# A change to a kernel

A Trainium2 kernel in Tile for eight cores. Each change is traced through the code before it is run; then its result is given, and at the end why.

## The inputs

From the reference program:

~~~python
kernel_name = 'mk_seq_postln_d1_jaxref_r4_9e5422'
~~~

The reference program's inputs, by name, type and shape, before any split over the cores:

~~~text
L0_attn_x: bfloat16 [4, 1024, 512]
L0_attn_Wq_sem: bfloat16 [512, 512]
L0_attn_Wk_sem: bfloat16 [512, 128]
L0_attn_Wq_geo: bfloat16 [512, 512]
L0_attn_Wk_geo: bfloat16 [512, 128]
L0_attn_Wv: bfloat16 [512, 256]
L0_attn_Wo: bfloat16 [1024, 512]
L0_attn_logit_scale: bfloat16 [16]
L0_ffn_SU_ug: bfloat16 [512]
L0_ffn_SU_dp: bfloat16 [2048]
L0_ffn_Wscale_ug: bfloat16 [4096]
L0_ffn_Wscale_dp: bfloat16 [512]
L0_ffn_W_up: bfloat16 [2048, 512]
L0_ffn_W_gate: bfloat16 [2048, 512]
L0_ffn_W_down: bfloat16 [512, 2048]
~~~

## The kernel

This version passes the check below.

~~~python
import numpy as np
import ml_dtypes
import concourse.bass as bass
import concourse.tile as tile
from concourse import mybir
from contextlib import ExitStack
F32 = mybir.dt.float32
BF = mybir.dt.bfloat16
ACT = mybir.ActivationFunctionType
ALU = mybir.AluOpType
AX = mybir.AxisListType
ALL8 = ("core_a", "core_b", "hbm")
NEG = -1.0e9
def input_shard_spec():
    return {
        "L0_attn_x": (("core_a", "core_b"), None, None),
        "L0_ffn_W_up": (ALL8, None),
        "L0_ffn_W_gate": (ALL8, None),
        "L0_ffn_W_down": (ALL8, None),
        "L0_ffn_Wscale_dp": (ALL8,),
    }
def _bf(a):
    return np.ascontiguousarray(np.asarray(a, np.float32).astype(ml_dtypes.bfloat16))
C_ID, C_H, C_HN, C_DS, C_M4, C_M8, C_M2, C_VM, C_END = 0, 128, 256, 384, 400, 404, 412, 414, 478
T_C, T_K, T_QR, T_M, T_LM, T_END = 0, 432, 560, 1584, 1632, 2144
def _tables():
    t = {}
    inv = 1.0 / 10000.0 ** (np.arange(0, 32, 2, dtype=np.float64) / 32)
    h1 = np.array([[1.0]])
    for _ in range(7):
        h1 = np.block([[h1, h1], [h1, -h1]])
    p = np.arange(128)
    c = np.zeros((128, C_END))
    c[:, C_ID : C_ID + 128] = np.eye(128)
    c[:, C_H : C_H + 128] = h1
    c[:, C_HN : C_HN + 128] = -h1
    c[p, C_DS + p % 16] = 1
    c[p, C_M4 + p // 32] = 1
    c[p, C_M8 + p // 16] = 1
    c[p, C_M2 + p // 64] = 1
    for j in range(8):
        c[p, C_VM + 8 * j + (2 * j + p // 64) % 8] = 1
    t["const"] = _bf(c)
    tri = np.where(p[None, :] <= p[:, None], 0.0, NEG)
    tb, ab = [], []
    for h in range(2):
        rem = [384 * h + 128 * j for j in range(3)] + [384 * (1 - h) + 128 * j for j in range(3)]
        loc = [768 + 128 * h, 768 + 128 * (1 - h)]
        m = np.zeros((128, T_END))
        cw = np.zeros((128, 6, 2, 33))
        for j, base in enumerate(rem):
            a = (base + p)[:, None] * inv[None, :]
            for b in range(2):
                sl = slice(64 * b, 64 * b + 64)
                cw[sl, j, b, 0:16] = np.cos(a[sl]) / 64
                cw[sl, j, b, 16:32] = np.sin(a[sl]) / 64
                cw[sl, j, b, 32] = 1 / 64
        m[:, 0:396] = cw.reshape(128, 396)
        m[:, 428] = 1 / 256
        k = []
        for base in loc:
            a = (base + p)[:, None] * inv[None, :]
            cc, ss = np.cos(a), np.sin(a)
            k.append(np.concatenate([cc, cc, -ss, ss], 1))
        m[:, T_K : T_K + 128] = np.stack(k, 1).reshape(128, 128)
        own = np.concatenate([384 * h + np.arange(384), loc[0] + p])
        ang = own[None, :] * inv[p % 16][:, None]
        m[:, T_QR : T_QR + 512] = np.cos(ang)
        m[:, T_QR + 512 : T_QR + 1024] = np.sin(ang)
        blk_end = np.concatenate([[s + 63, s + 127] for s in rem])
        a_ = np.ones((128, 4))
        b_ = np.zeros((128, 2))
        mk = np.zeros((128, 4, 12))
        for j, base in enumerate(rem[:3] + loc[:1]):
            pos = base + p
            mk[:, j] = np.where(blk_end[None, :] <= pos[:, None], 0.0, NEG)
            none = pos < 63
            a_[none, j] = 0.0
            if j == 0:
                b_[none] = [1 / 268.0, 256 / 268.0]
        m[:, T_M : T_M + 48] = mk.reshape(128, 48)
        m[:, T_LM : T_LM + 512] = np.concatenate([tri, np.full((128, 128), NEG if h == 0 else 0.0)] * 2, 1)
        tb.append(m)
        ab.append(np.concatenate([a_, b_], 1))
    t["tab"] = _bf(np.stack(tb))
    t["abtab"] = np.ascontiguousarray(np.stack(ab).astype(np.float32))
    return t
def kernel(tc, ins, outs):
    nc = tc.nc
    out = outs[0]
    tabs = {k: nc.inline_tensor(v, name="tb_" + k) for k, v in _tables().items()}
    V, S, G, PE, SY = nc.vector, nc.scalar, nc.gpsimd, nc.tensor, nc.sync
    pid = SY.partition_id()
    half = SY.snap(pid % 2)
    x_in = ins["L0_attn_x"]
    with ExitStack() as es:
        cst = es.enter_context(tc.sbuf_pool(name="cst", bufs=1))
        wk2 = es.enter_context(tc.sbuf_pool(name="wk2", bufs=2))
        ovp = es.enter_context(tc.sbuf_pool(name="ovp", bufs=1))
        psf = es.enter_context(tc.psum_pool(name="psf", bufs=5))
        psl = es.enter_context(tc.psum_pool(name="psl", bufs=3))
        def ps():
            return psf.tile([128, 512], F32, name="f")
        def pl_():
            return psl.tile([128, 512], F32, name="l")
        def pt():
            return ps()[:].bitcast(BF)
        def ptl():
            return pl_()[:].bitcast(BF)
        K = 1024
        OFF = dict(
            oall=0, oall3a=24 * K, oall3b=28 * K, wqs=0, qg=8 * K, ra=12 * K, rb=14 * K, wqG=16 * K, wT=20 * K, wkg=24 * K, wks=25 * K, wv=26 * K, z=28 * K,
            hB=32 * K, om=36 * K, kgs=36 * K, t1=37 * K, t2=38 * K, hb0=32 * K, hb1=36 * K, bf0=32 * K, bf1=36 * K,
            hA=40 * K, wus=44 * K, wgs=46 * K, selS=48 * K, selG=49 * K, selA=50 * K,
        )
        def sb(shape, dt, name):
            if name in OFF:
                return ovp.tile(shape, dt, name=name, offset=OFF[name])
            return cst.tile(shape, dt, name=name)
        ET = mybir.EngineType
        es.enter_context(tc.manual_schedule(engines={ET.PE, ET.DVE, ET.Activation, ET.Pool}))
        const = sb([128, C_END], BF, "const")
        wus = sb([128, 2, 512], BF, "wus")
        wgs = sb([128, 2, 512], BF, "wgs")
        vec = sb([128, 16], BF, "vec")
        xa = sb([128, 8, 512], BF, "xa")
        xv = x_in[0]
        wkg = sb([128, 4, 128], BF, "wkg")
        wks = sb([128, 4, 128], BF, "wks")
        wv = sb([128, 4, 256], BF, "wv")
        tab = sb([128, T_END], BF, "tab")
        wqs = sb([128, 2, 4, 512], BF, "wqs")
        lsb = sb([128, 16], BF, "lsb")
        wds = sb([64, 16, 128], BF, "wds")
        abtab = sb([128, 6], F32, "abtab")
        wo = sb([128, 8, 512], BF, "wo")
        wsc = ins["L0_ffn_Wscale_ug"]
        def ldx(dst, start, n):
            SY.dma_start(out=dst, in_=xv[bass.ds(start, n * 128), :].rearrange("(j p) d -> p j d", p=128))
        def ldt(a, b):
            SY.dma_start(out=tab[:, a:b], in_=tabs["tab"][bass.ds(half, 1), :, a:b].rearrange("a p n -> p (a n)"))
        gpid = G.partition_id()
        def ldw(dst, nm):
            SY.dma_start(out=dst, in_=ins[nm][:, :].rearrange("(p c) n -> p c n", c=4))
        S.dma_start(out=const[:], in_=tabs["const"][:, :])
        ldx(xa[:, 0:3, :], half * 384, 3)
        ldx(xa[:, 3:4, :], half * 128 + 768, 1)
        ldw(wqs[:, 0], "L0_attn_Wq_sem")
        G.dma_start(out=lsb[:], in_=ins["L0_attn_logit_scale"][:].partition_broadcast(128))
        ldt(0, T_QR)
        ldx(xa[:, 4:7, :], half * (-384) + 384, 3)
        ldx(xa[:, 7:8, :], half * (-128) + 896, 1)
        for u in range(2):
            G.dma_start(
                out=vec[:, 2 * u : 2 * u + 2], in_=wsc[bass.ds(gpid * 256 + 2048 * u, 256)].rearrange("(t p) -> p t", p=128)
            )
        G.dma_start(out=vec[:, 4:6], in_=ins["L0_ffn_SU_dp"][bass.ds(gpid * 256, 256)].rearrange("(t p) -> p t", p=128))
        G.dma_start(out=vec[:, 6:10], in_=ins["L0_ffn_SU_ug"][:].rearrange("(t p) -> p t", p=128))
        ldw(wqs[:, 1], "L0_attn_Wq_geo")
        ldt(T_QR, T_LM)
        ldw(wkg[:], "L0_attn_Wk_geo")
        ldw(wks[:], "L0_attn_Wk_sem")
        ldw(wv[:], "L0_attn_Wv")
        SY.dma_start(out=wus[:], in_=ins["L0_ffn_W_up"][:, :].rearrange("(t p) n -> p t n", p=128))
        SY.dma_start(out=wgs[:], in_=ins["L0_ffn_W_gate"][:, :].rearrange("(t p) n -> p t n", p=128))
        SY.dma_start(out=wo[:], in_=ins["L0_attn_Wo"][:, :].rearrange("(c p) n -> p c n", p=128))
        SY.dma_start(out=abtab[:], in_=tabs["abtab"][bass.ds(half, 1), :, :].rearrange("a p n -> p (a n)"))
        ldt(T_LM, T_END)
        SY.dma_start(out=wds[:].rearrange("p a n -> p (a n)"), in_=ins["L0_ffn_W_down"][:, :])
        G.dma_start(out=vec[0:64, 10:11], in_=ins["L0_ffn_Wscale_dp"][:].rearrange("(t p) -> p t", p=64))
        warm = sb([128, 1], F32, "warm")
        V.memset(warm[:], 0.0)
        S.activation(out=warm[:], in_=warm[:], func=ACT.Exp)
        wz = sb([128, 512], BF, "wz")
        V.memset(wz[:], 0.0)
        kT = sb([128, 4, 2, 256], BF, "kT")
        selA = sb([128, 4, 64], BF, "selA")
        selB = sb([128, 2, 8, 64], BF, "selB")
        V.memset(selA[:], 0.0)
        V.memset(selB[:], 0.0)
        V.memset(kT[:], 0.0)
        p = ps()
        for _ in range(11):
            PE.matmul(p[:], wz[:, 0:128], wz[:], start=True, stop=True)
        ident, hp, hn = (const[:, a : a + 128] for a in (C_ID, C_H, C_HN))
        hm4, hm8, hm2 = const[:, C_M4 : C_M4 + 4], const[:, C_M8 : C_M8 + 8], const[:, C_M2 : C_M2 + 2]
        wug = [sb([128, 8, 1024], BF, f"wug{s}") for s in range(2)]
        wd = sb([128, 8, 1024], BF, "wd")
        ces = ExitStack()
        cc = ces.enter_context(
            tc.collective(replica_groups=[list(range(8))], shared_outs=[wug[0][:], wug[1][:], wd[:]], sems=3)
        )
        selS = sb([128, 4, 4, 32], BF, "selS")
        idg = ident.rearrange("p (g d) -> p g d", g=4)
        G.tensor_copy(selS[:], idg.unsqueeze(2).to_broadcast([128, 4, 4, 32]))
        selG = sb([128, 2, 2, 2, 4, 16], BF, "selG")
        for ch in range(2):
            for s in range(2):
                src = idg[:, 2 * ch : 2 * ch + 2, 16 * s : 16 * s + 16]
                G.tensor_copy(selG[:, ch, s], src.unsqueeze(2).to_broadcast([128, 2, 4, 16]))
        G.tensor_copy(selA[:, :, 0:32], idg)
        for s in range(2):
            G.tensor_copy(selB[:, s, :, 32 + 16 * s : 48 + 16 * s], ident.rearrange("p (h d) -> p h d", h=8))
        lsc = sb([128, 16], F32, "lsc")
        S.activation(out=lsc[:], in_=lsb[:], func=ACT.Exp)
        V.tensor_scalar(out=lsc[:], in0=lsc[:], scalar1=float(1.0 / np.sqrt(32.0)), scalar2=None, op0=ALU.mult)
        def head_scale(mask, n, name):
            tmp = sb([128, 16 // n, n], F32, name + "t")
            V.tensor_tensor(
                out=tmp[:],
                in0=lsc[:].rearrange("p (a n) -> p a n", n=n),
                in1=mask.unsqueeze(1).to_broadcast([128, 16 // n, n]),
                op=ALU.mult,
            )
            r = sb([128, 16 // n], F32, name)
            V.tensor_reduce(out=r[:], in_=tmp[:], axis=AX.X, op=ALU.add)
            return r
        sc4, sc8 = head_scale(hm4, 4, "sc4"), head_scale(hm8, 8, "sc8")
        xT = sb([128, 4, 5, 128], BF, "xT")
        def xpose(slot, tl, eng):
            p = ptl() if slot > 2 else pt()
            for c in range(4):
                PE.transpose(p[:, 128 * c : 128 * c + 128], xa[:, tl, c::4], ident)
            src = p[:, 0:512].rearrange("p (c t) -> p c t", c=4)
            if eng is V:
                V.tensor_copy(xT[:, :, slot, :], src)
            else:
                S.copy(xT[:, :, slot, :], src)
        xpose(0, 0, V)
        xpose(1, 1, S)
        xpose(2, 2, V)
        xpose(3, 3, S)
        xo = xT[:, :, 0:4, :].rearrange("p c t n -> p c (t n)")
        qS = sb([128, 4, 512], BF, "qS")
        for g in range(4):
            p = ps()
            for c in range(4):
                PE.matmul(p[:], wqs[:, 0, c, 128 * g : 128 * g + 128], xo[:, c], start=(c == 0), stop=(c == 3))
            S.activation(out=qS[:, g, :], in_=p[:], func=ACT.Copy, scale=sc4[:, g : g + 1])
        wkx = sb([128, 4, 4, 2, 16], BF, "wkx")
        wkg5 = wkg[:].rearrange("p c (g s d) -> p c g s d", g=4, s=2)
        G.tensor_scalar(out=wkx[:, :, :, 0], in0=wkg5[:, :, :, 1], scalar1=-1.0, scalar2=None, op0=ALU.mult)
        G.tensor_copy(wkx[:, :, :, 1], wkg5[:, :, :, 0])
        z = sb([128, 4, 432], BF, "z")
        for c in range(4):
            p = ps()
            for j in range(6):
                tl = j if j < 3 else j + 1
                PE.matmul(p[:, 66 * j : 66 * j + 66], xa[:, tl, c::4], tab[:, 66 * j : 66 * j + 66], start=True, stop=True)
            PE.matmul(p[:, 396:432], xa[:, 3, c::4], tab[:, 396:432], start=True, stop=False)
            PE.matmul(p[:, 396:432], xa[:, 7, c::4], tab[:, 396:432], start=False, stop=True)
            S.copy(z[:, c], p[:, 0:432])
        zb = z[:, :, 0:396].rearrange("p c (n k) -> p c n k", k=33)
        def zmean(c, n):
            return z[:, c, 32 : 32 + 33 * (n - 1) + 1 : 33]
        wqG = sb([128, 4, 2, 2, 8, 16], BF, "wqG")
        for ch in range(2):
            for s in range(2):
                V.tensor_copy(
                    wqG[:, :, ch, s],
                    wqs[:, 1, :, 256 * ch : 256 * ch + 256].rearrange("p c (h s d) -> p s c h d", h=8, s=2)[:, s],
                )
        qg = sb([128, 2, 2, 512], BF, "qg")
        qr = sb([128, 2, 2, 512], BF, "qr")
        ra = sb([128, 2, 512], BF, "ra")
        rb = sb([128, 2, 512], BF, "rb")
        cosb, sinb = tab[:, T_QR : T_QR + 512], tab[:, T_QR + 512 : T_QR + 1024]
        def q_geo(ch, s):
            p = ps()
            for c in range(4):
                PE.matmul(p[:], wqG[:, c, ch, s].rearrange("p h d -> p (h d)"), xo[:, c], start=(c == 0), stop=(c == 3))
            S.activation(out=qg[:, s, ch, :], in_=p[:], func=ACT.Copy, scale=sc8[:, ch : ch + 1])
        def rope_a(ch):
            G.tensor_tensor(out=qr[:, 0, ch], in0=qg[:, 0, ch], in1=cosb, op=ALU.mult)
            V.tensor_tensor(out=qr[:, 1, ch], in0=qg[:, 0, ch], in1=sinb, op=ALU.mult)
            V.tensor_tensor(out=rb[:, ch], in0=qg[:, 1, ch], in1=cosb, op=ALU.mult)
            V.tensor_tensor(out=ra[:, ch], in0=qg[:, 1, ch], in1=sinb, op=ALU.mult)
        def rope_b(ch):
            V.tensor_tensor(out=qr[:, 1, ch], in0=qr[:, 1, ch], in1=rb[:, ch], op=ALU.add)
            V.tensor_tensor(out=qr[:, 0, ch], in0=qr[:, 0, ch], in1=ra[:, ch], op=ALU.subtract)
        wsu = sb([128, 2], F32, "wsu")
        V.tensor_tensor(out=wsu[:], in0=vec[:, 0:2], in1=vec[:, 4:6], op=ALU.mult)
        sug = sb([128, 4], F32, "sug")
        V.tensor_scalar(out=sug[:], in0=vec[:, 6:10], scalar1=float(512.0**-0.5), scalar2=None, op0=ALU.mult)
        diag = sb([128, 4, 128], BF, "diag")
        for t in range(2):
            V.tensor_scalar(out=diag[:, t], in0=ident, scalar1=wsu[:, t : t + 1], scalar2=None, op0=ALU.mult)
            V.tensor_scalar(out=diag[:, 2 + t], in0=ident, scalar1=vec[:, 2 + t : 3 + t], scalar2=None, op0=ALU.mult)
        wT = sb([128, 4, 2, 2, 128], BF, "wT")
        def w_transpose(c):
            p = ps()
            for s in range(2):
                for u in range(2):
                    r = 2 * s + u
                    PE.matmul(
                        p[:, 128 * r : 128 * r + 128], (wgs if u else wus)[:, s, 128 * c : 128 * c + 128], diag[:, 2 * u + s], start=True, stop=True
                    )
            S.copy(wT[:, c].rearrange("p s u n -> p (s u n)"), p[:])
        q_geo(0, 0)
        q_geo(0, 1)
        xpose(4, 7, S)
        rope_a(0)
        rope_b(0)
        q_geo(1, 0)
        q_geo(1, 1)
        for c in range(4):
            w_transpose(c)
        rope_a(1)
        pg = ps()
        pgv = pg[:, 0:192].rearrange("p (n f) -> p n f", f=16)
        for c in range(4):
            PE.matmul(pgv, wkg[:, c], zb[:, c, :, 0:16], start=(c == 0), stop=False)
        for c in range(4):
            PE.matmul(pgv, wkx[:, c].rearrange("p g s d -> p (g s d)"), zb[:, c, :, 16:32], start=False, stop=(c == 3))
        pm = ps()
        for c in range(4):
            PE.matmul(pm[:, 0:12], wks[:, c], zmean(c, 12), start=(c == 0), stop=(c == 3))
        for g in range(4):
            for c in range(4):
                for s in range(2):
                    PE.matmul(
                        pm[64 * s : 64 * s + 64, 16 + 16 * g : 16 + 16 * g + 13],
                        wv[:, c, 64 * g : 64 * g + 64],
                        zmean(c, 13),
                        start=False,
                        stop=(c == 3),
                        skip_group_check=True,
                    )
        gsel = sb([128, 12, 16], F32, "gsel")
        V.tensor_tensor(out=gsel[:], in0=pgv, in1=const[:, C_DS : C_DS + 16].unsqueeze(1).to_broadcast([128, 12, 16]), op=ALU.mult)
        kp = sb([128, 2, 12], BF, "kp")
        with nc.allow_low_precision(reason="bf16 keys"):
            V.tensor_reduce(out=kp[:, 1], in_=gsel[:], axis=AX.X, op=ALU.add)
        S.copy(kp[:, 0], pm[:, 0:12])
        rope_b(1)
        pr = ps()
        for g in range(4):
            o = pr[:, 12 * g : 12 * g + 12]
            PE.matmul(o, selS[:, g].rearrange("p h d -> p (h d)"), kp[:, 0], start=True, stop=True)
        for ch in range(2):
            for s in range(2):
                o = pr[:, 48 + 12 * (2 * ch + s) : 60 + 12 * (2 * ch + s)]
                PE.matmul(o, selG[:, ch, s].rearrange("p g h d -> p (g h d)"), kp[:, 1], start=True, stop=True)
        kbS = sb([128, 4, 4, 12], BF, "kbS")
        kbG = sb([128, 4, 8, 12], BF, "kbG")
        for kb, off, mask, n in ((kbS, 0, hm4, 4), (kbG, 48, hm8, 8)):
            V.tensor_tensor(
                out=kb[:],
                in0=pr[:, off : off + 48].rearrange("p (a n) -> p a n", a=4).unsqueeze(2).to_broadcast([128, 4, n, 12]),
                in1=mask.unsqueeze(1).unsqueeze(3).to_broadcast([128, 4, n, 12]),
                op=ALU.mult,
            )
        vbd = sb([128, 8, 8, 13], BF, "vbd")
        pvv = pm[:, 16:80].rearrange("p (g n) -> p g n", g=4)[:, :, 0:13]
        vm = const[:, C_VM : C_VM + 64].rearrange("p (j h) -> p j h", j=8)
        for jj in range(2):
            V.tensor_tensor(
                out=vbd[:].rearrange("p (g j) h n -> p j g h n", j=2)[:, jj],
                in0=pvv.unsqueeze(2).to_broadcast([128, 4, 8, 13]),
                in1=vm.rearrange("p (g j) h -> p j g h", j=2)[:, jj].unsqueeze(3).to_broadcast([128, 4, 8, 13]),
                op=ALU.mult,
            )
        def had_mm(s, co2):
            p = ps()
            for k in range(2):
                co = 2 * co2 + k
                for ci in range(4):
                    hm = hn if bin(ci & co).count("1") % 2 else hp
                    PE.matmul(
                        p[:, 256 * k : 256 * k + 256],
                        hm,
                        wT[:, ci, s].rearrange("p u n -> p (u n)"),
                        start=(ci == 0),
                        stop=(ci == 3),
                    )
            return p
        wugm = [sb([128, 4, 256], BF, f"wugm{s}") for s in range(2)]
        def had_evac(s, co2, p, eng):
            for k in range(2):
                co = 2 * co2 + k
                src = p[:, 256 * k : 256 * k + 256]
                if eng[k] is S:
                    S.activation(out=wugm[s][:, co, :], in_=src, func=ACT.Copy, scale=sug[:, co : co + 1])
                else:
                    V.tensor_scalar(out=wugm[s][:, co, :], in0=src, scalar1=sug[:, co : co + 1], scalar2=None, op0=ALU.mult)
        def had_send(s):
            cc.remote_dma_broadcast_einops(
                wug[s][:], wugm[s][:].rearrange("p c n -> p (c n)"), remote_sem=cc.sems[s], repeat="R p f -> S p R f"
            )
        qL = sb([128, 8, 128], BF, "qL")
        lqp = {}
        def local_q_mm(b, p):
            lqp[b] = p
            for jj in range(4):
                j = 4 * b + jj
                o = p[:, 128 * jj : 128 * jj + 128]
                a = 2 * (j % 2)
                PE.matmul(o, selA[:, a : a + 2].rearrange("p s k -> p (s k)"), qS[:, j // 2, 384:512], start=True, stop=False)
                a = 2 * (j % 4)
                for s in range(2):
                    PE.matmul(o, selB[:, s, a : a + 2].rearrange("p s k -> p (s k)"), qr[:, s, j // 4, 384:512], start=False, stop=(s == 1))
        def local_q_evac(b):
            S.copy(qL[:, 4 * b : 4 * b + 4].rearrange("p j n -> p (j n)"), lqp[b][:])
        knA = sb([128, 8, 2, 64], BF, "knA")
        vn = sb([128, 2, 256], BF, "vn")
        kgs = sb([128, 2, 4, 32], F32, "kgs")
        t1 = sb([128, 2, 4, 32], F32, "t1")
        t2 = sb([128, 2, 4, 32], F32, "t2")
        def local_k():
            pk = pl_()
            for i, slot in enumerate((3, 4)):
                for w, o in ((wkg, 0), (wks, 128)):
                    for c in range(4):
                        PE.matmul(pk[:, 256 * i + o : 256 * i + o + 128], xT[:, c, slot, :], w[:, c], start=(c == 0), stop=(c == 3))
            return pk[:].rearrange("p (i k g d) -> p i k g d", i=2, k=2, g=4)
        def local_v(p, i):
            for c in range(4):
                PE.matmul(p[:, 256 * i : 256 * i + 256], xT[:, c, 3 + i, :], wv[:, c], start=(c == 0), stop=(c == 3))
        def k_rope(pk4):
            kt = tab[:, T_K : T_K + 128].rearrange("p (i k d) -> p i k d", i=2, k=2)
            for i in range(2):
                S.copy(knA[:, 4 * i : 4 * i + 4, :, 0:32], pk4[:, i, 1].unsqueeze(2).to_broadcast([128, 4, 2, 32]))
            for i in range(2):
                G.tensor_tensor(out=t1[:, i], in0=kgs[:, i], in1=kt[:, i, 0].unsqueeze(1).to_broadcast([128, 4, 32]), op=ALU.mult)
                for s in range(2):
                    G.tensor_tensor(
                        out=t2[:, i, :, 16 * s : 16 * s + 16],
                        in0=kgs[:, i, :, 16 - 16 * s : 32 - 16 * s],
                        in1=kt[:, i, 1, 16 * s : 16 * s + 16].unsqueeze(1).to_broadcast([128, 4, 16]),
                        op=ALU.mult,
                    )
            G.tensor_tensor(
                out=knA[:, :, :, 32:64],
                in0=t1[:].rearrange("p i g d -> p (i g) d").unsqueeze(2).to_broadcast([128, 8, 2, 32]),
                in1=t2[:].rearrange("p i g d -> p (i g) d").unsqueeze(2).to_broadcast([128, 8, 2, 32]),
                op=ALU.add,
            )
        def local_kT():
            p = ptl()
            for i in range(2):
                for g in range(4):
                    PE.transpose(
                        p[:, g * 256 + i * 128 : g * 256 + i * 128 + 128],
                        knA[:, 4 * i + g].rearrange("p a b -> p (a b)"),
                        ident,
                    )
            for s in range(2):
                r = slice(64 * s, 64 * s + 64)
                V.tensor_copy(kT[r, :, s, :], p[r, :].rearrange("p (g n) -> p g n", g=4))
        def mexp(t):
            return tab[:, T_M + 12 * t : T_M + 12 * t + 12].unsqueeze(1).to_broadcast([128, 16, 12])
        x2 = sb([128, 4, 512], BF, "x2")
        x2T = sb([128, 4, 512], BF, "x2T")
        mhalf = sb([128, 1], F32, "mhalf")
        G.memset(mhalf[:], -0.5)
        def ln_stats(zz, sfx=""):
            st = wk2.tile([128, 6], F32, name="st" + sfx)
            V.bn_stats(st[:], zz)
            mv = wk2.tile([128, 2], F32, name="mv" + sfx)
            V.bn_aggr(mv[:], st[:])
            rs = wk2.tile([128, 1], F32, name="rs" + sfx)
            V.tensor_scalar(out=rs[:], in0=mv[:, 1:2], scalar1=1e-5, scalar2=None, op0=ALU.add)
            G.tensor_tensor(out=rs[:], in0=rs[:], in1=mhalf[:], op=ALU.pow)
            return mv, rs
        def ln_apply(dst, zz, mv, rs):
            V.tensor_scalar(out=dst, in0=zz, scalar1=mv[:, 0:1], scalar2=rs[:, 0:1], op0=ALU.subtract, op1=ALU.mult)
        def ln_apply_act(dst, zz, mv, rs):
            nb = wk2.tile([128, 1], F32, name="nb")
            V.scalar_tensor_tensor(out=nb[:], in0=mv[:, 0:1], scalar=-1.0, in1=rs[:], op0=ALU.mult, op1=ALU.mult)
            S.activation(out=dst, in_=zz, func=ACT.Identity, scale=rs[:, 0:1], bias=nb[:, 0:1])
        def x2_transpose(t, q, eng):
            for c in range(4):
                PE.transpose(q[:, 128 * c : 128 * c + 128], x2[:, t, 128 * c : 128 * c + 128], ident)
            src = q[:, 0:512].rearrange("p (c n) -> p c n", c=4)
            (eng.copy if eng is S else eng.tensor_copy)(x2T[:, :, 128 * t : 128 * t + 128], src)
        def pool_scores(o, t):
            r = slice(128 * t, 128 * t + 128)
            for g in range(4):
                PE.matmul(o[:, 48 * g : 48 * g + 48], qS[:, g, r], kbS[:, g].rearrange("p h n -> p (h n)"), start=(g == 0), stop=False, skip_group_check=True)
            for ch in range(2):
                for s in range(2):
                    PE.matmul(
                        o[:, 96 * ch : 96 * ch + 96],
                        qr[:, s, ch, r],
                        kbG[:, 2 * ch + s].rearrange("p h n -> p (h n)"),
                        start=False,
                        stop=False,
                        skip_group_check=True,
                    )
            PE.matmul(o.rearrange("p (h n) -> p h n", h=16), ident, mexp(t), start=False, stop=True, skip_group_check=True)
        def butterfly(cur, dst, st):
            iv = cur[:].rearrange("p (b two s) n -> p b two (s n)", two=2, s=st)
            ov = dst[:].rearrange("p (b two s) n -> p b two (s n)", two=2, s=st)
            G.tensor_tensor(out=ov[:, :, 0], in0=iv[:, :, 0], in1=iv[:, :, 1], op=ALU.add)
            G.tensor_tensor(out=ov[:, :, 1], in0=iv[:, :, 0], in1=iv[:, :, 1], op=ALU.subtract)
        smR = sb([128, 48, 12], F32, "smR")
        mxR = sb([128, 48], F32, "mxR")
        suR = sb([128, 48], F32, "suR")
        ppR = sb([128, 48, 13], BF, "ppR")
        G.memset(ppR[:, 16:48, 12:13], 0.0)
        pTR = sb([104, 6, 128], BF, "pTR")
        smL = sb([128, 16, 12], F32, "smL")
        nm = sb([128, 16], F32, "nm")
        lmask = tab[:, T_LM : T_LM + 512]
        pl = sb([128, 16, 256], BF, "pl")
        lsum = sb([128, 16], F32, "lsum")
        lp = {}
        def pair_mm(hg):
            p = lp[hg] = pl_()
            PE.matmul(p[:], qL[:, hg], kT[:, hg // 2].rearrange("p s n -> p (s n)"), start=True, stop=False)
            PE.matmul(p[:], ident, lmask, start=False, stop=True)
        def pair_max(hg):
            ml = wk2.tile([128, 2], F32, name="ml")
            V.tensor_reduce(out=ml[:], in_=lp[hg][:].rearrange("p (h n) -> p h n", h=2), axis=AX.X, op=ALU.max, negate=True)
            r = slice(2 * hg, 2 * hg + 2)
            V.tensor_tensor(out=nm[:, r], in0=nm[:, r], in1=ml[:], op=ALU.min)
        def pair_exp(hg):
            for s in range(2):
                h = 2 * hg + s
                S.activation(
                    out=pl[:, h, :], in_=lp[hg][:, 256 * s : 256 * s + 256], func=ACT.Exp, bias=nm[:, h : h + 1], accum_out=lsum[:, h : h + 1]
                )
        sdp = sb([64, 1], F32, "sdp")
        V.tensor_scalar(out=sdp[:], in0=vec[0:64, 10:11], scalar1=float(2048.0**-0.5), scalar2=None, op0=ALU.mult)
        ddp = sb([64, 64], BF, "ddp")
        V.tensor_scalar(out=ddp[:], in0=const[0:64, C_ID : C_ID + 64], scalar1=sdp[:, 0:1], scalar2=None, op0=ALU.mult)
        G.tensor_copy(ppR[:, 0:16, 12:13], abtab[:, 5:6].unsqueeze(1).to_broadcast([128, 16, 1]))
        ppL = sb([128, 16, 13], BF, "ppL")
        G.memset(ppL[:, :, 12:13], 0.0)
        hA = sb([128, 16, 384], BF, "hA")
        hB = sb([128, 16, 128], BF, "hB")
        order = [2 * r + s for s in range(2) for r in range(8)]
        def wsl(m, u, c):
            o = 256 * c + 128 * u
            return wug[m % 2][:, m // 2, o : o + 128]
        up = {}
        def up_mm(m):
            pgt, pu = up[m] = ps(), ps()
            for dstp, u in ((pgt, 1), (pu, 0)):
                for c in range(4):
                    PE.matmul(dstp[:, 0:384], wsl(m, u, c), x2T[:, c, 0:384], start=(c == 0), stop=(c == 3))
        def up_act(m):
            pgt, pu = up[m]
            sg = wk2.tile([128, 384], BF, name="sg")
            S.activation(out=sg[:], in_=pgt[:, 0:384], func=ACT.Silu)
            V.tensor_tensor(out=hA[:, m, :], in0=pu[:, 0:384], in1=sg[:], op=ALU.mult)
        sgt = {}
        def up_tanh_act(m):
            sg = sgt[m] = wk2.tile([128, 384], BF, name="sg")
            S.activation(out=sg[:], in_=up[m][0][:, 0:384], func=ACT.Tanh, scale=0.5)
        def up_tanh_dve(m):
            pgt, pu = up[m]
            sg = sgt[m]
            V.scalar_tensor_tensor(out=sg[:], in0=sg[:], scalar=1.0, in1=pgt[:, 0:384], op0=ALU.add, op1=ALU.mult)
            V.scalar_tensor_tensor(out=hA[:, m, :], in0=pu[:, 0:384], scalar=0.5, in1=sg[:], op0=ALU.mult, op1=ALU.mult)
        h0 = had_mm(0, 0)
        had_evac(0, 0, h0, (S, S))
        pA, pB = ps(), ps()
        pool_scores(pA[:, 0:192], 0)
        pool_scores(pA[:, 192:384], 1)
        pool_scores(pB[:, 0:192], 2)
        groups = ((pA, 0, 32), (pB, 32, 16))
        h0 = had_mm(0, 1)
        for p, a, n in groups:
            v = p[:, 0 : 12 * n].rearrange("p (h n) -> p h n", n=12)
            V.tensor_reduce(out=mxR[:, a : a + n], in_=v, axis=AX.X, op=ALU.max)
            V.tensor_tensor(out=smR[:, a : a + n], in0=v, in1=mxR[:, a : a + n].unsqueeze(2).to_broadcast([128, n, 12]), op=ALU.subtract)
            S.activation(out=smR[:, a : a + n], in_=smR[:, a : a + n], func=ACT.Exp)
            if a == 0:
                had_evac(0, 1, h0, (S, S))
        had_send(0)
        vwo = sb([104, 2, 512], BF, "vwo")
        for a in range(2):
            p = ps()
            for j in range(4):
                PE.matmul(p[0:104, :], vbd[:, 4 * a + j].rearrange("p h n -> p (h n)"), wo[:, 4 * a + j, :], start=(j == 0), stop=(j == 3))
            S.copy(vwo[:, a, :], p[0:104, :])
        hb0 = sb([128, 4, 256], F32, "hb0")
        hb1 = sb([128, 4, 256], F32, "hb1")
        h1p = {}
        def had1_mm(a):
            p = h1p[a] = pl_()
            for k in range(2):
                PE.matmul(p[:, 256 * k : 256 * k + 256], hp, wT[:, 2 * a + k, 1].rearrange("p u n -> p (u n)"), start=True, stop=True)
        def had1_evac(a):
            S.copy(hb0[:, 2 * a : 2 * a + 2, :].rearrange("p a n -> p (a n)"), h1p[a][:])
        had1_mm(0)
        had1_mm(1)
        had1_evac(0)
        qt = pt()
        pos = [ps(), ps(), ps()]
        PE.matmul(pos[0][:], ident, xa[:, 0, :], start=True, stop=False)
        for gi, (_, a, n) in enumerate(groups):
            r = slice(a, a + n)
            k0, k1 = a // 8, (a + n) // 8
            V.tensor_reduce(out=suR[:, r], in_=smR[:, r], axis=AX.X, op=ALU.add)
            V.reciprocal(suR[:, r], suR[:, r])
            V.tensor_tensor(out=ppR[:, r, 0:12], in0=smR[:, r], in1=suR[:, r].unsqueeze(2).to_broadcast([128, n, 12]), op=ALU.mult)
            if a == 0:
                V.tensor_scalar(
                    out=ppR[:, 0:16, 0:12], in0=ppR[:, 0:16, 0:12], scalar1=abtab[:, 0:1], scalar2=abtab[:, 4:5], op0=ALU.mult, op1=ALU.add
                )
            for k in range(k0, k1):
                PE.transpose(qt[0:104, 128 * k : 128 * k + 128], ppR[:, 8 * k : 8 * k + 8].rearrange("p h n -> p (h n)"), ident)
            (V.tensor_copy if gi else S.copy)(pTR[:, k0:k1].rearrange("p a n -> p (a n)"), qt[0:104, 128 * k0 : 128 * k1])
            if gi == 0:
                PE.matmul(pos[1][:], ident, xa[:, 1, :], start=True, stop=False)
                PE.matmul(pos[2][:], ident, xa[:, 2, :], start=True, stop=False)
        for t in range(3):
            for a in range(2):
                PE.matmul(pos[t][:], pTR[:, 2 * t + a, :], vwo[:, a, :], start=False, stop=(a == 1))
        had1_evac(1)
        local_q_mm(1, ps())
        ms = [ln_stats(pos[0][:], "0"), ln_stats(pos[1][:], "1")]
        ln_apply_act(x2[:, 0, :], pos[0][:], *ms[0])
        ms.append(ln_stats(pos[2][:], "2"))
        pk4 = local_k()
        S.copy(kgs[:], pk4[:, :, 0])
        ln_apply_act(x2[:, 1, :], pos[1][:], *ms[1])
        x2_transpose(0, pt(), S)
        local_q_mm(0, pl_())
        ln_apply(x2[:, 2, :], pos[2][:], *ms[2])
        x2_transpose(1, pt(), S)
        x2_transpose(2, pt(), V)
        pvl = pl_()
        local_v(pvl, 0)
        k_rope(pk4)
        local_q_evac(0)
        local_q_evac(1)
        cc.wait_inc(cc.sems[0], 16, acquire=[wug[0][:]])
        aT = sb([128, 8, 128], BF, "aT")
        wdT = sb([128, 16, 64], BF, "wdT")
        bf0 = sb([128, 16, 64], F32, "bf0")
        bf1 = sb([128, 16, 64], F32, "bf1")
        wdm = sb([128, 16, 64], BF, "wdm")
        def wd_transpose(a):
            p = pl_()
            for m in range(8):
                PE.matmul(p[:, 64 * m : 64 * m + 64], wds[:, 8 * a + m, :], ddp[:], start=True, stop=True)
            V.tensor_copy(wdT[:, 8 * a : 8 * a + 8, :].rearrange("p a n -> p (a n)"), p[:])
        def wd_hadamard(a):
            p = pl_()
            PE.matmul(p[:], hp, wdT[:, 8 * a : 8 * a + 8, :].rearrange("p a n -> p (a n)"), start=True, stop=True)
            S.copy(bf0[:, 8 * a : 8 * a + 8, :].rearrange("p a n -> p (a n)"), p[:])
        def wd_butterflies():
            butterfly(bf0, bf1, 1)
            butterfly(bf1, bf0, 2)
            butterfly(bf0, bf1, 4)
            butterfly(bf1, wdm, 8)
            cc.remote_dma_broadcast_einops(
                wd[:], wdm[:].rearrange("p c n -> p (c n)"), remote_sem=cc.sems[2], repeat="R p f -> S p R f"
            )
        def wug1_send():
            for co in range(4):
                S.activation(out=wugm[1][:, co, :], in_=hb0[:, co, :], func=ACT.Copy, scale=sug[:, co : co + 1])
            had_send(1)
        side = {
            1: wug1_send,
            3: lambda: wd_transpose(0),
            4: lambda: wd_transpose(1),
            5: lambda: wd_hadamard(0),
            6: lambda: (wd_hadamard(1), wd_butterflies()),
        }
        exL = sb([128, 16, 12], F32, "exL")
        up_mm(order[0])
        butterfly(hb0, hb1, 1)
        butterfly(hb1, hb0, 2)
        local_v(pvl, 1)
        up_tanh_act(order[0])
        S.copy(vn[:].rearrange("p i n -> p (i n)"), pvl[:])
        local_kT()
        pL = pl_()
        pool_scores(pL[:, 0:192], 3)
        vL = pL[:, 0:192].rearrange("p (h n) -> p h n", n=12)
        S.copy(smL[:], vL)
        up_tanh_dve(order[0])
        V.tensor_reduce(out=nm[:], in_=vL, axis=AX.X, op=ALU.max, negate=True)
        up_mm(order[1])
        pair_mm(0)
        for k in range(1, 9):
            j = k - 1
            up_tanh_act(order[k])
            pair_max(j)
            if j == 7:
                V.tensor_tensor(out=smL[:], in0=smL[:], in1=nm[:].unsqueeze(2).to_broadcast([128, 16, 12]), op=ALU.add)
            up_tanh_dve(order[k])
            pair_exp(j)
            if j == 7:
                S.activation(out=exL[:], in_=smL[:], func=ACT.Exp)
                break
            if k == 7:
                cc.wait_inc(cc.sems[1], 16, acquire=[wug[1][:]])
            up_mm(order[k + 1])
            pair_mm(j + 1)
            if k in side:
                side[k]()
        su = sb([128, 16], F32, "su")
        V.tensor_reduce(out=su[:], in_=exL[:], axis=AX.X, op=ALU.add)
        V.tensor_tensor(out=su[:], in0=su[:], in1=lsum[:], op=ALU.add)
        ri = sb([128, 16], F32, "ri")
        V.reciprocal(ri[:], su[:])
        def pooled_probs():
            V.tensor_tensor(out=ppL[:, :, 0:12], in0=exL[:], in1=ri[:].unsqueeze(2).to_broadcast([128, 16, 12]), op=ALU.mult)
        def norm(g):
            for h in range(4 * g, 4 * g + 4):
                V.tensor_scalar(out=pl[:, h, :], in0=pl[:, h, :], scalar1=ri[:, h : h + 1], scalar2=None, op0=ALU.mult)
        plTs = {}
        def ptrans(g):
            q = ptl()
            qv = q[:].rearrange("p (h i n) -> p h i n", h=4, i=2)
            for h in range(4):
                for i in range(2):
                    PE.transpose(qv[:, h, i], pl[:, 4 * g + h, 128 * i : 128 * i + 128], ident)
            plTs[g] = plT = wk2.tile([128, 4, 2, 128], BF, name="plT")
            (S.copy if g % 2 else V.tensor_copy)(plT[:].rearrange("p h i n -> p (h i n)"), q[:])
        def pvmul(g):
            pa = pl_()
            for s in range(2):
                for i in range(2):
                    PE.matmul(
                        pa[64 * s : 64 * s + 64, 0:256],
                        vn[:, i, 64 * g : 64 * g + 64],
                        plTs[g][:].rearrange("p (a s) i n -> p s i a n", s=2)[:, s, i],
                        start=(i == 0),
                        stop=(i == 1),
                    )
            (V.tensor_copy if g % 2 else S.copy)(aT[:, 2 * g : 2 * g + 2, :].rearrange("p a n -> p (a n)"), pa[:, 0:256])
        pTL = sb([104, 2, 128], BF, "pTL")
        loc = {}
        def ppl_trans():
            q = ptl()
            for a in range(2):
                PE.transpose(q[0:104, 128 * a : 128 * a + 128], ppL[:, 8 * a : 8 * a + 8].rearrange("p h n -> p (h n)"), ident)
            V.tensor_copy(pTL[:].rearrange("p a n -> p (a n)"), q[0:104, 0:256])
        def out_proj():
            p = loc["p"] = pl_()
            PE.matmul(p[:], ident, xa[:, 3, :], start=True, stop=False)
            for a in range(2):
                PE.matmul(p[:], pTL[:, a, :], vwo[:, a, :], start=False, stop=False)
            for j in range(8):
                PE.matmul(p[:], aT[:, j, :], wo[:, j, :], start=False, stop=(j == 7))
        def local_ln():
            mv, rs = ln_stats(loc["p"][:], "3")
            ln_apply(x2[:, 3, :], loc["p"][:], mv, rs)
        steps = {
            11: (lambda: ptrans(0),),
            12: (lambda: pvmul(0), lambda: ptrans(1)),
            13: (lambda: pvmul(1), lambda: ptrans(2)),
            14: (lambda: pvmul(2), lambda: ptrans(3)),
            15: (lambda: pvmul(3), ppl_trans),
        }
        for k in range(9, 16):
            up_mm(order[k])
            for f in steps.get(k, ()):
                f()
            up_act(order[k])
            if k < 13:
                norm(k - 9)
            if k == 13:
                pooled_probs()
        cc.wait_inc(cc.sems[2], 16, acquire=[wd[:]])
        ces.close()
        om = sb([128, 4, 512], BF, "om")
        oall = sb([128, 3, 8, 512], BF, "oall")
        oall3a = sb([128, 8, 256], BF, "oall3a")
        oall3b = sb([128, 8, 256], BF, "oall3b")
        c2 = es.enter_context(
            tc.collective(replica_groups=[list(range(8))], shared_outs=[oall[:, t] for t in range(3)] + [oall3a[:], oall3b[:]], sems=5)
        )
        def up_b():
            for b in range(4):
                pgt, pu = ps(), ps()
                ms = order[4 * b : 4 * b + 4]
                for dstp, u in ((pgt, 1), (pu, 0)):
                    for k, m in enumerate(ms):
                        for c in range(4):
                            PE.matmul(dstp[:, 128 * k : 128 * k + 128], wsl(m, u, c), x2T[:, c, 384:512], start=(c == 0), stop=(c == 3))
                sg = wk2.tile([128, 512], BF, name="sgB")
                S.activation(out=sg[:], in_=pgt[:], func=ACT.Silu)
                V.tensor_tensor(
                    out=hB[:, ms[0] : ms[0] + 7 : 2, :],
                    in0=pu[:].rearrange("p (k n) -> p k n", k=4),
                    in1=sg[:].rearrange("p (k n) -> p k n", k=4),
                    op=ALU.mult,
                )
        def send(t):
            n = 2 if t == 3 else 1
            w = 512 // n
            ov = out[:, :, :]
            for f in range(n):
                dst = oall[:, t] if t < 3 else (oall3a, oall3b)[f][:]
                c2.remote_dma_broadcast_einops(dst, om[:, t, w * f : w * f + w], remote_sem=c2.sems[t + f], repeat="R p f -> S p R f")
                c2.wait_inc(c2.sems[t + f], 16, acquire=[dst])
                for h in range(2):
                    base = 384 * h + 128 * t if t < 3 else 768 + 128 * h
                    src = dst.rearrange("p (b h) d -> p h b d", h=2)[:, h]
                    SY.dma_start(out=ov[:, base : base + 128, w * f : w * f + w].rearrange("b p d -> p b d"), in_=src)
        def down(t):
            p = pl_()
            for k, m in enumerate(order):
                PE.matmul(
                    p[:].rearrange("p (r o) -> p r o", r=8),
                    hA[:, m, 128 * t : 128 * t + 128],
                    wd[:, :, 64 * m : 64 * m + 64],
                    start=(k == 0),
                    stop=(k == 15),
                )
            zz = wk2.tile([128, 512], F32, name="zz")
            V.tensor_tensor(out=zz[:], in0=p[:], in1=x2[:, t, :], op=ALU.add)
            mv, rs = ln_stats(zz[:], "o")
            ln_apply(om[:, t, :], zz[:], mv, rs)
            send(t)
        def down_last():
            st = sb([128, 2, 6], F32, "stL")
            hs = []
            for f in range(2):
                p = pl_()
                hs.append(p)
                PE.matmul(p[:, 0:256], ident, x2[:, 3, 256 * f : 256 * f + 256], start=True, stop=False)
                for k, m in enumerate(order):
                    PE.matmul(
                        p[:, 0:256].rearrange("p (r o) -> p r o", r=4),
                        hB[:, m, :],
                        wd[:, 4 * f : 4 * f + 4, 64 * m : 64 * m + 64],
                        start=False,
                        stop=(k == 15),
                    )
                V.bn_stats(st[:, f], p[:, 0:256])
            mv = sb([128, 2], F32, "mvL")
            V.bn_aggr(mv[:], st[:])
            rs = sb([128, 1], F32, "rsL")
            V.tensor_scalar(out=rs[:], in0=mv[:, 1:2], scalar1=1e-5, scalar2=None, op0=ALU.add)
            G.tensor_tensor(out=rs[:], in0=rs[:], in1=mhalf[:], op=ALU.pow)
            ln_apply_act(om[:, 3, 256:512], hs[1][:, 0:256], mv, rs)
            ln_apply(om[:, 3, 0:256], hs[0][:, 0:256], mv, rs)
            send(3)
        down(0)
        out_proj()
        local_ln()
        down(1)
        x2_transpose(3, pt(), V)
        down(2)
        up_b()
        down_last()
~~~

## The check

Each version is built for the chip and then run in the instruction-level simulator with its race detector on. The run must end, and the outputs must be finite and agree with the reference within bounds. A version can fail by a data race, a semaphore race, a deadlock, NaN or inf, wrong values, a read of memory that it has not written, or a refusal by the build. The simulator fills memory that was never written with NaN and refuses most reads of bytes that still belong to an earlier tile. Tile gives a tile its slot at its first write; tiles of one tag take their slots in the order in which the code first writes them, while other ready work may be reordered; a deadlock over slots is found when the kernel is built.

## Change 1, to the kernel above

~~~diff
--- before.py
+++ after.py
@@ -3,6 +3,7 @@
 import concourse.bass as bass
 import concourse.tile as tile
 from concourse import mybir
+from concourse.libnrt import PhysicalAddress, get_dma_mask_from_physical, logical_to_physical_core_id
 from contextlib import ExitStack
 F32 = mybir.dt.float32
 BF = mybir.dt.bfloat16
@@ -783,18 +784,39 @@
                     in1=sg[:].rearrange("p (k n) -> p k n", k=4),
                     op=ALU.mult,
                 )
+        def store(t, src8, c0, w):
+            ov = out[:, :, :]
+            for h in range(2):
+                base = 384 * h + 128 * t if t < 3 else 768 + 128 * h
+                src = src8.rearrange("p (b h) d -> p h b d", h=2)[:, h]
+                SY.dma_start(out=ov[:, base : base + 128, c0 : c0 + w].rearrange("b p d -> p b d"), in_=src)
         def send(t):
-            n = 2 if t == 3 else 1
-            w = 512 // n
-            ov = out[:, :, :]
-            for f in range(n):
-                dst = oall[:, t] if t < 3 else (oall3a, oall3b)[f][:]
-                c2.remote_dma_broadcast_einops(dst, om[:, t, w * f : w * f + w], remote_sem=c2.sems[t + f], repeat="R p f -> S p R f")
-                c2.wait_inc(c2.sems[t + f], 16, acquire=[dst])
-                for h in range(2):
-                    base = 384 * h + 128 * t if t < 3 else 768 + 128 * h
-                    src = dst.rearrange("p (b h) d -> p h b d", h=2)[:, h]
-                    SY.dma_start(out=ov[:, base : base + 128, w * f : w * f + w].rearrange("b p d -> p b d"), in_=src)
+            c2.remote_dma_broadcast_einops(oall[:, t], om[:, t, :], remote_sem=c2.sems[t], repeat="R p f -> S p R f")
+            c2.wait_inc(c2.sems[t], 16, acquire=[oall[:, t]])
+            store(t, oall[:, t], 0, 512)
+        def send_last():
+            halves = (oall3a, oall3b)
+            for arm in tc.SwitchCoreId([ET.Pool]):
+                rank = arm.logical % 8
+                node = arm.node_id_4
+                first = arm.logical - rank
+                phys = [logical_to_physical_core_id(first + r, node, trn_type="TRN2") for r in range(8)]
+                masks = [get_dma_mask_from_physical(q, phys[0]) for q in phys]
+                pa = PhysicalAddress.from_phys(phys[0], node_id=node)
+                for f in range(2):
+                    c2.remote_dma(
+                        halves[f][:, rank, :],
+                        om[:, 3, 256 * f : 256 * f + 256],
+                        remote_sem=c2.sems[3 + f],
+                        pid=pa.pnc,
+                        routing_id=pa.rid,
+                        dma_engine_mask=masks[rank],
+                    )
+                if rank == 0:
+                    for f in range(2):
+                        c2.wait_inc(c2.sems[3 + f], sum(bin(m).count("1") for m in masks), acquire=[halves[f][:]])
+            for f in range(2):
+                store(3, halves[f][:], 256 * f, 256)
         def down(t):
             p = pl_()
             for k, m in enumerate(order):
@@ -833,7 +855,7 @@
             G.tensor_tensor(out=rs[:], in0=rs[:], in1=mhalf[:], op=ALU.pow)
             ln_apply_act(om[:, 3, 256:512], hs[1][:, 0:256], mv, rs)
             ln_apply(om[:, 3, 0:256], hs[0][:, 0:256], mv, rs)
-            send(3)
+            send_last()
         down(0)
         out_proj()
         local_ln()
~~~

### Trace

1. Hunks in order.
 - Import hunk: adds `PhysicalAddress`, `get_dma_mask_from_physical` and `logical_to_physical_core_id`.
 - `store(t, src8, c0, w)`: the two output DMAs per tile, now in a helper. It touches `out` and the source buffer.
 - `send(t)`: reduced to the one-piece case, touching `oall[:, t]`, `om[:, t, :]` and `c2.sems[t]`.
 - `send_last()`: new. It touches `oall3a`, `oall3b` ([128, 8, 256] BF each, at 24K and 28K), `om[:, 3]`, and `c2.sems[3]` and `c2.sems[4]`. It has one Pool arm per core.
 - `down_last`: `send(3)` becomes `send_last()`.

2. `send(t)` for t = 0, 1, 2. The old code had n = 1, w = 512, f = 0, so dst was `oall[:, t]`, the semaphore `c2.sems[t]` and the columns 0:512. The new code broadcasts `om[:, t, :]`, waits for 16 on the same semaphore, and calls `store(t, oall[:, t], 0, 512)`. For t = 2 the base is 384 * h + 256, which gives rows 256:384 and 640:768, as before. The three calls come from `down(0)`, `down(1)` and `down(2)`; `send(3)` has no caller left. This hunk is equivalent.

3. `store` for t = 3. With f = 0 it is `store(3, halves[0][:], 0, 256)`, base 768 + 128 * h, columns 0:256; with f = 1, columns 256:512. The source view `src8.rearrange("p (b h) d -> p h b d", h=2)[:, h]` takes four ranks of one parity, the batches for that half. This equals the old pair. The partition stays dim 0 on the SBUF side, as the Trainium skill's SBUF page requires. Shapes and addresses close.

4. Sources of the last exchange. `ln_apply_act(om[:, 3, 256:512], ...)` and `ln_apply(om[:, 3, 0:256], ...)` precede `send_last()`. Each arm reads `om[:, 3, 256 * f : 256 * f + 256]`, 256 columns by 128 partitions. The destination `halves[f][:, rank, :]` is also [128, 256]. Every rank names a distinct row of the middle dimension, so the eight senders do not overlap.

5. Who receives? In each arm the target is built from `pa = PhysicalAddress.from_phys(phys[0], node_id=node)`, with `pid=pa.pnc` and `routing_id=pa.rid`. `phys[0]` is the core of `first + 0`, that is rank 0.
 - Arm rank 0: writes `halves[f][:, 0, :]` on rank 0.
 - Arm rank 3: writes `halves[f][:, 3, :]` on rank 0.
 - Arm rank 7: writes `halves[f][:, 7, :]` on rank 0.
 No arm names another receiver. The old call with `repeat="R p f -> S p R f"` put all eight pieces on every core. After the change, ranks 1 to 7 receive nothing in `oall3a` or `oall3b`.

6. Semaphore count on rank 0. Rank r sends with `dma_engine_mask=masks[r]`, and the wait is `sum(bin(m).count("1") for m in masks)`, the bits of all eight masks. If each engine in the mask posts one increment, the sum is exactly the full arrival count, the only count the DMA page of the Trainium skill accepts as landed data. The body of `remote_dma` is not printed, so the per-engine increment is an assumption. The two halves use `sems[3]` and `sems[4]`, so they cannot fill each other's count. No fault shows there.

7. Can the arms block each other? All Pool arms issue their two sends before any wait; only rank 0 waits afterwards. Ranks 1 to 7 have no `wait_inc` in their arms, and rank 0 needs only the sends of the eight ranks. No cycle is visible. Whether the collective requires every shared output to be acquired by every core is not shown.

8. Who reads? The lines
 `for f in range(2):`
 `store(3, halves[f][:], 256 * f, 256)`
 stand at the indentation of `for arm in tc.SwitchCoreId([ET.Pool]):`, not inside it and not under `if rank == 0:`. They are Sync DMAs with no condition on the core. The question is whether ranks 1 to 7 skip them: nothing in `store` tests the rank, so all eight cores read all of `oall3a` and `oall3b`.

9. What those bytes hold on ranks 1 to 7.
 - `oall3a` is 24K to 28K. Earlier tiles there are `wkg` (24K, 4 * 128 * 2 = 1024 B), `wks` (25K, 1024 B) and `wv` (26K, 4 * 256 * 2 = 2048 B). The whole range holds attention weights, the data of older tiles.
 - `oall3b` is 28K to 32K. `z` lies there with 4 * 432 * 2 = 3456 B, so bytes 3456 to 4095 of the range, 640 B per partition, have no writer. `hb0`, `hB` and `bf0` start at 32K, and `oall` ends at 24K, so nothing else reaches them.
 Rank 1, for example, stores f = 0 first and reads `wkg` in b = 0, where rank 0's normalized output should be. With f = 1, the end of rank index 6 and all of rank index 7 (512 B each) come from bytes 3456 on: 128 B of index 6 and 512 B of index 7, never written.

10. Can the `acquire` in the rank 0 arm help the others? It may satisfy the builder's dependency tracking for the traced program. At run time that instruction executes only on rank 0, and it fills no bytes on other cores. So the build can accept the store while seven cores still read memory that was not filled.

11. Could the output of ranks 1 to 7 be unimportant? Which cores' outputs are compared is not printed. The old code gave every core the full result and had every core store it. Even if only rank 0's output counts, the read itself takes place in the simulated run on seven cores, and the check names a read of unwritten memory as a failure. On rank 0 itself the data is complete.

12. Remaining place: reuse of the bytes on rank 0. `oall3a` and `oall3b` are listed in the `shared_outs` of `c2`, opened before `down(0)`. Their earlier owners were last read by `local_k`, `local_v` and the pooled matmuls, all earlier than `c2`. The handshake inside the collective is unprinted; the declared buffers are the same as before.

13. Weighing. The import names, the arm attributes and the mask count are secondary and rest on unseen code. The certain defect, on every schedule, is the gather to rank 0 alone followed by unconditional stores on all cores. The first such store on ranks 1 to 7 reads bytes of `oall3a` still carrying `wkg`, `wks` and `wv`; the second also reads 640 B never written. The forecast is a refused read of stale or unwritten memory. If the simulator let it through, NaN or wrong outputs on those cores would follow.

Verdict before the run: it reads memory that it has not written, or goes out of bounds (chance of passing: 9 in 100).

### Result

The version read memory that it had not written, or went out of bounds.

~~~text
concourse.bass_interp.WorkerFailure: Worker process crashed during simulation: 5 (exit code 1), 6 (exit code 1), 7 (exit code 1)
Worker 5 raised RuntimeError: Attempt to read data for sbuf tensor oall3a_1156 (id: 131) accessed memory that's potentially conflicting with
- wkg_118 (line 119, id: 11)
- wks_119 (line 119, id: 12)
- wv_120 (line 119, id: 13)
[len(self.mem_ids
~~~

## Trying a fix

Steps 5, 8 and 9 found it: workers 5, 6 and 7 are ranks that nobody sends to. The message ties their read of `oall3a_1156` (id 131) to `wkg_118` (11), `wks_119` (12) and `wv_120` (13), then is cut. The stores belong in rank 0's Pool arm.

~~~diff
--- before.py
+++ after.py
@@ -785,14 +785,14 @@
                     op=ALU.mult,
                 )
-        def store(t, src8, c0, w):
+        def store(t, src8, c0, w, eng):
             ov = out[:, :, :]
             for h in range(2):
                 base = 384 * h + 128 * t if t < 3 else 768 + 128 * h
                 src = src8.rearrange("p (b h) d -> p h b d", h=2)[:, h]
-                SY.dma_start(out=ov[:, base : base + 128, c0 : c0 + w].rearrange("b p d -> p b d"), in_=src)
+                eng.dma_start(out=ov[:, base : base + 128, c0 : c0 + w].rearrange("b p d -> p b d"), in_=src)
         def send(t):
             c2.remote_dma_broadcast_einops(oall[:, t], om[:, t, :], remote_sem=c2.sems[t], repeat="R p f -> S p R f")
             c2.wait_inc(c2.sems[t], 16, acquire=[oall[:, t]])
-            store(t, oall[:, t], 0, 512)
+            store(t, oall[:, t], 0, 512, SY)
         def send_last():
             halves = (oall3a, oall3b)
@@ -816,6 +816,5 @@
                     for f in range(2):
                         c2.wait_inc(c2.sems[3 + f], sum(bin(m).count("1") for m in masks), acquire=[halves[f][:]])
-            for f in range(2):
-                store(3, halves[f][:], 256 * f, 256)
+                        store(3, halves[f][:], 256 * f, 256, G)
         def down(t):
             p = pl_()
~~~

Only rank 0 now reads `oall3a` and `oall3b`, after its arm's own count, and the DMAs go out on Pool, the engine the switch names. All sends precede the stores, so no cycle arises. Ranks 1 to 7 leave rows 768 to 1023 of `out` unwritten: if their outputs are compared, the run fails. The mask count is also unproven. Rank 0 as sole receiver suggests that only its output counts. Chance of passing: 60 in 100.

The patched version passed the check.

The run confirms that stores in rank 0's arm cure the stale read; the patched version was not run on a chip. "All sends precede the stores" holds arm by arm. "Their read" is too wide: the printed lines give Worker 5's only. Given up are the Sync queue for the last stores and rows 768 to 1023 of `out` on ranks 1 to 7, which the check did not miss. No other place needs mending.

## Why change 1 failed

The deciding rule, no read of bytes of an earlier tile, is the simulator's. Before the change the broadcast protected the stores: it put all eight pieces on every core, and each core's stores waited for the 16 announced there. Now the join pads the arms that announce nothing, so ranks 1 to 7 do not hang. On a chip (not run) the failing version would store old weights and leftover bytes on those ranks. Whether anything uses those copies is not printed, so harm is unclear.

The trace in hindsight. The trace's forecast was right. Steps 5 and 8 decided it, and step 9's layout recounts correctly.

Step 7 is false in "only rank 0 waits afterwards": `wait_inc` by default executes nothing and holds no engine. In the failing version the stores after the join are what wait, on every rank, and the join pads the ranks that announced nothing. Step 10 is false in "At run time that instruction executes only on rank 0", for the same reason.

Step 6 rested on unseen `remote_dma`; the patched version keeps that count and passed, so it holds in the simulator. Step 11's doubt is settled that far: the patched version delivers the last tile only to rank 0 and stores it only there, and the check passed.

To carry over. When an all-to-all exchange is narrowed to one receiver, check that every read of the receive buffer after the switch is narrowed too, or that each other core has written those bytes; an announced count on one arm fills no bytes on the rest.
